# A change to a kernel

A Trainium2 kernel in Tile. Each change is traced through the code before it is run; then its result is given, and at the end why.

## The inputs

From the reference program:

~~~python
kernel_name = 'mk_conv_preact_d4_conv_nchw1024_54e504'
~~~

The reference program's inputs, by name, type and shape:

~~~text
x: float32 [1, 1024, 64, 64]
L0_conv_log_A: float32 [64]
L0_conv_dt_w: float32 [1, 64]
L0_conv_dt_b: float32 [1]
L0_conv_ln_w: float32 [64, 64]
L0_conv_ln_b: float32 [64, 64]
L1_conv_weight: float32 [1024, 1024]
L1_conv_bias: float32 [1024, 1]
L2_conv_in_proj_w: float32 [3072, 1024]
L2_conv_in_proj_b: float32 [3072]
L2_conv_dw_w: float32 [1024, 1, 3]
L2_conv_dw_b: float32 [1024]
L2_conv_dbc_w: float32 [34, 1024]
L2_conv_dbc_b: float32 [34]
L2_conv_A_log: float32 [2, 8]
L2_conv_Dparam: float32 [2]
L2_conv_mobius: float32 [2, 4]
L2_conv_out_proj_w: float32 [1024, 1024]
L2_conv_out_proj_b: float32 [1024]
L3_conv_weight: float32 [1024, 1024]
L3_conv_bias: float32 [1024, 1]
~~~

## The kernel

This version passes the check below. Parts that the changes do not touch are left out, as marked.

~~~python
from contextlib import ExitStack
import numpy as np
import concourse.bass as bass
import concourse.tile as tile
from concourse import mybir
from concourse._compat import with_exitstack
F32 = mybir.dt.float32
BF16 = mybir.dt.bfloat16
I32 = mybir.dt.int32
AF = mybir.ActivationFunctionType
ALU = mybir.AluOpType
AX = mybir.AxisListType
PSUM = bass.MemoryType.PSUM
DRAM = bass.MemoryType.DRAM
P = 128
C = 1024
HW = 64
N = HW * HW
CT = C // P
NB = 8
FB = N // NB
TPB = FB // P
NT = N // P
R = FB // HW
HEADS, S, DH = 2, 8, 512
NF = 1 + 2 * S
OI = 3 * C // P
FAR = 1e30
LC = P // HEADS
LT = LC - S
NK = -(-N // LT)
NF2 = 3 * HEADS * S
HS = HEADS * S
BW = 64 + NF2
MW = 66
NSPEC = HEADS * S + 1
W1, WX, WR, WG, WO, W3 = range(6)
NW = 3
KH = CT // 2
OG = 2
NG = KH // OG
NP = NB // 2
QB = FB // 2
QO = OG * P
SIDES = {"P1": (0, "b11"), "P2": (1, "b21"), "P6": (4, "t2"), "P7": (5, "t3"), "P5": (3, "t1"),
         "P4": (2, "t4"), "P3": (6, "b22")}
ORDER_A = ["P1", "P2", "P6", "P7", "P5", "P4", "P3"]
ORDER_B = ["P1", "P3", "P2", "P6", "P7", "P5", "P4"]
ORDER_C = ["P1", "P3", "P2", "P5", "P6", "P7", "P4"]
ORDER_D = ["P1", "P5", "P2", "P6", "P7", "P4", "P3"]
HN = N // 2
T0 = HN // P
TR = HW // 2
TW = HW // T0
CH = 2
NPIECE = T0 // 4
_PAR = [("b1", CT), ("bin", OI), ("dww", 3 * CT), ("dwb", CT), ("bout", CT), ("b3", CT),
        ("logA", 2), ("lnw", NT), ("lnb", NT), ("dtw", T0), ("dtb", 1),
        ("Alog", S), ("D", 1), ("mob", 4 * HEADS), ("dbcb", HEADS * NF)]
_CST = [("ident", P), ("fold", LC), ("same", P), ("upto", LC), ("far", LC), ("eye", LC), ("eye8", S),
        ("spec", NF2), ("from", 1), ("to", NK), ("group", P), ("row", P),
        ("gx", NT), ("gy", NT), ("flip", 7)]
def _columns(spec):
    at, out = 0, {}
    for name, n in spec:
        out[name] = slice(at, at + n)
        at += n
    return out, at
PAR, NPAR = _columns(_PAR)
CST, NCST = _columns(_CST)
@with_exitstack
def tile_net(ctx: ExitStack, tc: tile.TileContext, x, par_d, cst_d, w_d, w2_d, dbcw_d, out):
    nc = tc.nc
    const = ctx.enter_context(tc.tile_pool(name="const", bufs=1))
    psum = ctx.enter_context(tc.tile_pool(name="psum", bufs=2, space=PSUM))
    gemm = [None]
    def ps_tp(name):
        return psum.tile([P, FB], F32, tag="tp", name=name)
    dram = ctx.enter_context(tc.tile_pool(name="dram", bufs=1, space=DRAM))
    def ps_tile(tag, bufs, name):
        pool = psum if tag == "tp" else phase[0]
        return pool.tile([P, FB], F32, tag=tag, bufs=bufs, name=name)
    x0_d, x1_d, x2_d = (dram.tile([C, N], F32, name=f"x{i}_d") for i in range(3))
    s_d = [[[dram.tile([P, KH * OG * P], F32, name=f"s{m}_{g}_{i}_d") for i in range(4)]
            for g in range(NG)] for m in range(NW)]
    s2_d = {m: dram.tile([7, 7, P, 2 * QO], F32, name=f"s2_{m}_d") for m in (WG, WO, W3)}
    res_d = dram.tile([C, N], F32, name="res_d")
    tok_d = dram.tile([HEADS * N + NSPEC, DH + NF2], F32, name="tok_d")
    y_d = dram.tile([HEADS * N + P * NK, DH], F32, name="y_d")
    perm_d = dram.tile([HEADS * N, 1], I32, name="perm_d")
    cst = const.tile([P, NCST], F32, name="cst")
    nc.sync.dma_start(cst, cst_d)
    par = const.tile([P, NPAR], F32, name="par")
    nc.sync.dma_start(par, par_d)
    ident = cst[:, CST["ident"]]
    def pcol(name, i, rows=P):
        at = PAR[name].start + i
        return par[:rows, at : at + 1]
    X = [None] * NB
    places = [2, 3, 0, 1]
    def load(nb, d):
        at = places.pop(0)
        places.append(at)
        X[nb] = image[:, :, at * FB : (at + 1) * FB]
        nc.sync.dma_start(X[nb], d[:, nb * FB : (nb + 1) * FB].rearrange("(ct p) n -> p ct n", p=P))
    def save(nb, d):
        nc.scalar.dma_start(d[:, nb * FB : (nb + 1) * FB].rearrange("(ct p) n -> p ct n", p=P), X[nb])
    small = ctx.enter_context(tc.tile_pool(name="small", bufs=2))
    images = ExitStack()
    xpool = images.enter_context(tc.tile_pool(name="xres", bufs=1))
    image = xpool.tile([P, CT, HN], F32, name="image")
    E_ = mybir.EngineType
    stats = const.tile([P, CT, NB, 6], F32, name="stats")
    def take_stats(nb, ct):
        return nc.vector.bn_stats(stats[:, ct, nb, :], X[nb][:, ct, :])
    eps5 = const.tile([P, 1], F32, name="eps5")
    nc.vector.memset(eps5, 1e-5)
    exp_ln = nc.scalar.preload_act_table_set("natural_log_exp_and_others")
    def finish_of(steps):
        while True:
            try:
                next(steps)
            except StopIteration as stop:
                return stop.value
    def rsqrt(v, n, name, rows=P):
        r = small.tile([P, CT], F32, tag="rs_r", name=f"{name}_r")[:rows, :n]
        t = small.tile([P, CT], F32, tag="rs_t", name=f"{name}_t")[:rows, :n]
        nc.scalar.activation(r, v, AF.Ln)
        nc.scalar.activation(r, r, AF.Exp, scale=-0.5)
        yield
        nc.vector.tensor_tensor(t, r, r, ALU.mult)
        nc.vector.scalar_tensor_tensor(t, t, -0.5, v, ALU.mult, ALU.mult)
        nc.vector.scalar_tensor_tensor(r, t, 1.5, r, ALU.add, ALU.mult)
        return r
    def moments(name, tiles, some=None, mv=None):
        if mv is None:
            mv = small.tile([P, 2, CT], F32, tag="gn_mv", name=f"{name}_mv")
        for i in range(len(tiles)) if some is None else some:
            nc.vector.bn_aggr(mv[:, :, i], stats[:, tiles[i]].rearrange("p a b -> p (a b)"))
        n = len(tiles)
        return mv if some is not None else (mv[:, 0, :n], mv[:, 1, :n])
    def columns(tiles, norm, norms):
        for i, ct in enumerate(tiles):
            norms[ct] = tuple(v[:, i : i + 1] for v in norm)
    def norm_steps(name, mean, var, n=CT, layernorm=False, finer=False):
        def tile_(what):
            return small.tile([P, CT], F32, tag=f"gn_{what}", name=f"{name}_{what}")[:, :n]
# ... lines 148 to 170 left out
    src = const.tile([P, NK], I32, name="src")
    dst_ = const.tile([P, NK], I32, name="dst")
    nc.vector.tensor_copy(src, cst[:, CST["from"]].to_broadcast([P, NK]))
    nc.vector.tensor_copy(dst_, cst[:, CST["to"]])
    diag = const.tile([P, LC], F32, name="diag")
    nc.vector.tensor_scalar(diag, cst[:, CST["eye"]], pcol("D", 0), None, ALU.mult)
    with tc.tile_pool(name="spec", bufs=1) as sp:
        rows = sp.tile([NSPEC, DH + NF2], F32, name="spec")
# ... lines 179 to 181 left out
    sort_pool = tc.tile_pool(name="sort", bufs=1, side="right")
    sorts = sort_pool.__enter__()
    lines = [sorts.tile([HEADS * NT, 2, P], F32, name=f"lines{i}") for i in range(2)]
    turned_ = [sorts.tile([P, 2, HEADS * NT], F32, name=f"turned{i}") for i in range(2)]
    swap = [sorts.tile([P, 2, P // 2], F32, name=f"swap{i}") for i in range(2)]
    order_i = sorts.tile([HEADS * NT, P], I32, name="order_i")
    nc.gpsimd.iota(order_i, pattern=[[1, P]], base=0, channel_multiplier=P)
    def make_scores():
        gx, gy = cst[:, CST["gx"]], cst[:, CST["gy"]]
        m4 = par[:, PAR["mob"]].rearrange("p (h i) -> p h i", h=HEADS)
        det = small.tile([P, 2, HEADS], F32, tag="mb_det", name="mb_det")
        for i in range(2):
            nc.vector.tensor_tensor(det[:, i], m4[:, :, i], m4[:, :, 3 - i], ALU.mult)
        dd = small.tile([P, HEADS], F32, tag="mb_d", name="mb_d")
# ... lines 196 to 199 left out
        ms = small.tile([P, HEADS, 4], F32, tag="mb_ms", name="mb_ms")
        nc.vector.tensor_tensor(ms, m4, rs.unsqueeze(2).to_broadcast([P, HEADS, 4]), ALU.mult)
        def t(name):
            return small.tile([P, HEADS, NT], F32, tag=f"mb_{name}", name=f"mb_{name}", bufs=1)
        def tt(out, a, b, op):
            nc.vector.tensor_tensor(out, a, b, op)
        def m(i):
            return ms[:, :, i : i + 1].to_broadcast([P, HEADS, NT])
# ... lines 208 to 263 left out
            def two(x):
                v = x.rearrange("p (u s l) -> p u s l", s=2, l=2 ** bit)
                return v[:, :, 0], v[:, :, 1]
# ... lines 267 to 273 left out
            def like(x):
                return x.rearrange("p (u l) -> p u l", l=2 ** bit)
# ... lines 276 to 286 left out
        def negate(v):
            eng.tensor_scalar(v, v, -1.0, None, ALU.mult)
        def turn_over(t, new):
            rows, _, w = t.shape
            yield "turn"
            pt = ps_tp("sort")
            for c in range(2):
                nc.tensor.transpose(pt[:w, c * rows : (c + 1) * rows], t[:, c], ident[:rows, :rows])
            yield "take"
            nc.scalar.copy(new.rearrange("p c w -> p (c w)"), pt[:w, : 2 * rows])
# ... lines 297 to 334 left out
    def sort_on(quiet, n):
        while coming[0] is not None:
            was = coming[0]
            if was == "compare":
                if n == 0 or not quiet:
                    return
                n -= 1
            coming[0] = next(order, None)
            if was != "compare" or coming[0] != "compare":
                return
    def pause(n, first=None):
        yield first
        for _ in range(n - 1):
            yield
    def sum_weights(m, pool, dma, parts=2, lag=(0, 0)):
        half = KH * OG * P // parts
        for g, at in ((g, slice(i * half, (i + 1) * half)) for g in range(NG) for i in range(parts)):
            def t(name, src=None):
                w = pool.tile([P, half], F32, tag=f"s_{name}", name=f"s{m}_{g}_{name}_{at.start}", bufs=1)
                if src is not None:
                    dma.dma_start(w, src)
                return w
# ... lines 357 to 367 left out
    def sum_weights2(m, pool, dma, width=P, lag=(0, 0)):
        eng = nc.gpsimd
        def sub(out, a, b):
            eng.tensor_tensor(out, a, b, ALU.subtract)
        for c in range(2 * QO // width):
            at = slice(c * width, (c + 1) * width)
            w = pool.tile([P, 7, 4, width], F32, tag="s2", name=f"s2_{m}_{c}", bufs=1)
# ... lines 375 to 397 left out
    mean0 = const.tile([P, CT], F32, name="mean0")
    sum0 = const.tile([P, CT, 2 * NPIECE], F32, name="sum0")
    sq0 = const.tile([P, CT, 2 * NPIECE], F32, name="sq0")
    with tc.issue_after(exp_ln.ins), tc.tile_pool(name="l0x", bufs=2) as lx, \
            tc.tile_pool(name="l0x2", bufs=1) as lx2, \
            tc.tile_pool(name="wsum0", bufs=1, side="right") as wsum0, \
            tc.tile_pool(name="l0", bufs=2) as l0, tc.tile_pool(name="ps0", bufs=2, space=PSUM) as ps0, \
            tc.manual_schedule(engines={E_.DVE, E_.Activation, E_.Pool, E_.PE, E_.SP}):
        NU, NI = CT // CH * 2, CT // CH * 2 * NPIECE
        low = {}
        def half(u):
            c, h = divmod(u, 2)
            return image[:, c * CH : (c + 1) * CH, :] if h else low[c]
        def bring(u):
            c, h = divmod(u, 2)
            if h == 0:
                low[c] = (lx if c in (1, 2) else lx2).tile([P, CH, HN], F32, tag="low", name=f"low{c}")
            nc.sync.dma_start(half(u), x[c * CH * P : (c + 1) * CH * P, h * HN : (h + 1) * HN].rearrange(
                "(ct p) n -> p ct n", p=P))
        def keep(c):
            return nc.sync.dma_start(x0_d[c * CH * P : (c + 1) * CH * P, :HN].rearrange(
                "(ct p) n -> p ct n", p=P), low[c])
        for u in (0, 1, 2, 3, 4, 5, 7):
            bring(u)
        negA0 = const.tile([P, 2], F32, name="negA0")
        nc.scalar.activation(negA0, par[:, PAR["logA"]], AF.Exp)
        nc.vector.tensor_scalar_mul(negA0, negA0, -1.0)
        negA = const.tile([P, S], F32, name="negA")
        nc.scalar.activation(negA, par[:, PAR["Alog"]], AF.Exp)
        nc.vector.tensor_scalar_mul(negA, negA, -1.0)
        dtm = l0.tile([P, T0, P], F32, name="dtm", bufs=1)
        for t in range(T0):
            nc.gpsimd.tensor_scalar(dtm[:, t, :], cst[:, CST["row"]], pcol("dtw", t), None, ALU.mult)
        carry = l0.tile([P, 2, T0], F32, name="carry", bufs=1)
        nc.vector.memset(sum0, 0.0)
        nc.vector.memset(sq0, 0.0)
        nmean0 = l0.tile([P, CT], F32, name="nmean0", bufs=1)
        def unit_stats(u, some):
            c, h = divmod(u, 2)
            for j in some:
                k, i = divmod(j, 4)
                nc.vector.bn_stats(stats[:, c * CH + k, 4 * h + i, :], half(u)[:, k, i * FB : (i + 1) * FB])
        norms = {}
        def norm_chunk(c):
            at = slice(c * CH, (c + 1) * CH)
            mean, var = moments(f"gn0_{c}", range(c * CH, c * CH + CH))
            nc.vector.tensor_copy(mean0[:, at], mean)
            nc.vector.tensor_scalar_mul(nmean0[:, at], mean, -1.0)
            norms[c] = yield from norm_steps(f"gn0_{c}", mean, var, CH, layernorm=True)
        xn, XT, PD, A, dt, PB = {}, {}, {}, {}, {}, {}
        def normalize(n):
            u, j = divmod(n, 4)
            q, k = divmod(j, CH)
            scale, bias = norms[u // 2]
            xn[n] = l0.tile([P, 2, TR, HW // 4], F32, tag=f"xn{k}", name=f"xn{n}")
            part = half(u)[:, k, :].rearrange("p (r a g w) -> p a g r w", r=TR, a=2, g=2)[:, q]
            nc.scalar.activation(xn[n], part, AF.Identity, bias=bias[:, k : k + 1], scale=scale[:, k : k + 1])
        def tile_in(u, t, k):
            v = xn[4 * u + CH * (t // 8) + k].rearrange("p g r w -> p (g r w)")
            return v.rearrange("p (g b j) -> p g j b", g=2, j=4)[:, t // 4 % 2, t % 4]
        def turn_in(i, share, tag="tp"):
            u, g = divmod(i, NPIECE)
            XT[i] = l0.tile([P, 4, CH * P], F32, tag="xt", name=f"xt{i}", bufs=10)
            for b in range(2):
                pt = (psum if tag == "tp" else ps0).tile([P, FB], F32, tag=tag, name=f"xpt{i}_{b}")
# ... lines 463 to 474 left out
        def row_dt(i):
            u, g = divmod(i, NPIECE)
            if g == 0:
                PD[u] = ps0.tile([P, FB], F32, tag="pd", name=f"pd{u}")
            for j in range(4):
                t = 4 * g + j
                nc.tensor.matmul(PD[u][:, : CH * P], dtm[:, t, :], XT[i][:, j, :], start=(t == 0), stop=(t == T0 - 1))
        def decay(u, step):
            if step == 0:
                e = l0.tile([P, CH * P], F32, tag="e", name=f"e{u}", bufs=1)
                m = l0.tile([P, CH * P], F32, tag="m", name=f"m{u}", bufs=1)
# ... lines 486 to 494 left out
            else:
                A[u] = ps0.tile([P, FB], F32, tag="a", name=f"a{u}")
                nc.scalar.activation(A[u][:, : CH * P], dt[u][1], AF.Exp, scale=negA0[:, u % 2 : u % 2 + 1])
        def scan(i):
            u, g = divmod(i, NPIECE)
            c, h = divmod(u, 2)
            for j in range(4):
                xt = XT[i][:, j, :]
                t = 4 * g + j
                nc.vector.tensor_tensor_scan(xt, A[u][:, : CH * P], xt, carry[:, h, t : t + 1] if c else 0.0,
                                             ALU.mult, ALU.add)
        def hand_on(i):
            u, g = divmod(i, NPIECE)
            if u + 2 < NU:
                (nc.gpsimd if u > 1 else nc.vector).tensor_copy(
                    carry[:, u % 2, 4 * g : 4 * g + 4], XT[i][:, :, CH * P - 1])
        def turn_back(i):
            PB[i] = []
            for k in range(CH):
                pb = ps0.tile([P, FB], F32, tag="pb", name=f"pb{i}_{k}")
                for j in range(4):
                    nc.tensor.transpose(pb[:, j * P : (j + 1) * P], XT[i][:, j, k * P : (k + 1) * P], ident)
                PB[i].append(pb)
        def add_up(i):
            u, g = divmod(i, NPIECE)
            c, h = divmod(u, 2)
            for k in range(CH):
                part = half(u)[:, k, :].rearrange("p (r g q j) -> p g r q j", r=TR, g=4, q=4)[:, g]
                at = h * NPIECE + g
                ps = PB[i][k].rearrange("p (j r q) -> p r q j", j=4, r=TR)
                nc.vector.scalar_tensor_tensor(part, ps, 1.0, part, ALU.mult, ALU.add,
                                               accum_out=sum0[:, c * CH + k, at : at + 1])
        def squares(u, j, g=None):
            c, h = divmod(u, 2)
            k, q = divmod(j, 2)
            ct = c * CH + k
            junk = l0.tile([P, HN // 2], BF16, tag="junk", name=f"junk{u}_{j}_{g}", bufs=1)
            if g is None:
                part, at = half(u)[:, k, q * HN // 2 : (q + 1) * HN // 2], h * NPIECE + q
            else:
                part = half(u)[:, k, :].rearrange("p (r w) -> p r w", r=TR)[:, :, 16 * g : 16 * g + 16]
                at = h * NPIECE + g
                junk = junk[:, :FB].rearrange("p (r w) -> p r w", r=TR)
            nc.scalar.activation(junk, part, AF.Square, bias=nmean0[:, ct : ct + 1], accum_out=sq0[:, ct, at : at + 1])
        sums = (None for m in (W1, WX) for _ in sum_weights(m, wsum0, nc.gpsimd, lag=(1, 0)))
        LEAD = 7
        scores = make_scores()
        def score(n):
            for _ in range(n):
                next(scores, None)
# ... lines 545 to 548 left out
        for _ in range(3):
# ... lines 550 to 557 left out
        for _ in scores:
# ... lines 559 to 625 left out
        for _ in sums:
# ... lines 627 to 630 left out
        mean1 = const.tile([P, CT], F32, name="mean1")
        var1 = const.tile([P, CT], F32, name="var1")
        off = l0.tile([P, CT], F32, name="off", bufs=1)
# ... lines 634 to 639 left out
    for nb in range(NB // 2, NB):
        X[nb] = image[:, :, (nb - NB // 2) * FB : (nb - NB // 2 + 1) * FB]
    one_step = ExitStack()
    wpool = one_step.enter_context(tc.tile_pool(name="wts", bufs=5, reuse_waits="tile"))
    gemm.append(one_step.enter_context(tc.tile_pool(name="gemm", bufs=2, space=PSUM)))
    bpool = one_step.enter_context(tc.tile_pool(name="bsets", bufs=KH, reuse_waits="tile"))
    turn_ = [0]
    def b_tile(name, k, pair):
        return bpool.tile([P, FB], F32, tag=name, name=f"{name}_{pair}_{k}")
    def b_sets(B, make, first=False, eng=None):
        def plain(name, row, col, upto=KH):
            B.setdefault(name, [])
            for k in range(len(B[name]), upto):
                t = b_tile(name, k, B["name"])
                make(t, row * KH + k, col)
                B[name].append(t)
        def comb(name, one, two, ks, eng):
            if name not in B:
                B[name] = [b_tile(name, k, B["name"]) for k in range(KH)]
            for k in ks:
                eng.tensor_tensor(B[name][k], B[one][k], B[two][k], ALU.subtract)
# ... lines 661 to 679 left out
    def weights(m, g, i):
        w = wpool.tile([P, KH, OG * P], F32, tag="w", name=f"w{m}_{g}_{i}")
        d = w_d[m, g, (0, 1, 3)[i]] if i < 3 else s_d[m][g][i - 3]
        with tc.issue_after(last_keep.ins):
            nc.sync.dma_start(w, d.rearrange("p (k o) -> p k o", k=KH))
        return w
    def multiply(m, B, put, add, fine=False, begun=False):
        for g in range(NG):
            one, two = ("A", "B") if turn_[0] == 0 else ("B", "A")
            turn_[0] ^= 1
            def banks(tag, what):
                return [gemm[-1].tile([P, FB], F32, tag=tag, name=f"mm{what}_{m}_{B['name']}_{g}_{i}")
                        for i in range(OG)]
            def some(to, w, name, fresh, o, ks=range(KH)):
                for k in ks:
                    nc.tensor.matmul(to[o], w[:, k, o * P : (o + 1) * P], B[name][k],
                                     start=(fresh and k == 0), stop=(k == KH - 1), skip_group_check=True)
            def product(to, i, name, fresh):
                w = weights(m, g, i)
                for o in range(OG):
                    some(to, w, name, fresh, o)
                    if fine and o == 0:
                        yield True
            def out(fn, row, col, ps):
                for o in range(OG):
                    fn(row * KH + g * OG + o, col, ps[o])
            b = banks(two, 2)
            if begun and g == 0:
                a = banks(one, 1)
                wb, wa = weights(m, g, 1), weights(m, g, 0)
                for to, w, name, o, then in ((b, wb, "b21", 0, None), (b, wb, "b21", 1, True),
                                             (a, wa, "b11", 0, True), (a, wa, "b11", 1, "rest")):
                    some(to, w, name, True, o, range(2))
                    if then:
                        yield then
                for to, w, name, fn in ((b, wb, "b21", put), (a, wa, "b11", add)):
                    for o in range(OG):
                        some(to, w, name, True, o, range(2, KH))
                    out(fn, 0, 0, to)
                    yield
            else:
                yield from product(b, 1, "b21", True)
                out(put, 0, 0, b)
                yield
                a = banks(one, 1)
                yield from product(a, 0, "b11", True)
                out(add, 0, 0, a)
                yield
            b = banks(two, 3)
            yield from product(b, 6, "b22", True)
            out(put, 0, 1, b)
            yield
            yield from product(a, 4, "t2", False)
            out(put, 1, 0, a)
            yield
            b = banks(two, 7)
            yield from product(b, 5, "t3", True)
            out(put, 1, 1, b)
            yield
            yield from product(a, 3, "t1", False)
            out(add, 0, 1, a)
            out(add, 1, 1, a)
            yield
            yield from product(b, 2, "t4", False)
            out(add, 1, 0, b)
            yield
    last_B = [None]
    def run(pairs, mats, make, put, add, before=None, after=None, last_eng=None, fine=False, tell=False, B=None, begun=None):
        def sets(i):
            B = begun if begun and i == 0 else {"name": f"{mats[0]}_{pairs[i]}"}
            def steps():
                if before is not None:
                    before(pairs[i])
                yield from b_sets(B, lambda t, ct, col: make(t, ct, 2 * pairs[i] + col), first=(i == 0),
                                  eng=last_eng if i == len(pairs) - 1 else None)
            return B, steps()
        if B is None:
            B, steps = sets(0)
            for _ in range(5 if begun is None else 0):
                next(steps)
        else:
            steps = iter(())
        for i, pair in enumerate(pairs):
            late = steps
            nxt, steps = sets(i + 1) if i + 1 < len(pairs) else (None, iter(()))
            left = 7 * NG * len(mats)
            for m in mats:
                for half in multiply(m, B, lambda o, c, ps: put(m, o, 2 * pair + c, ps),
                                     lambda o, c, ps: add(m, o, 2 * pair + c, ps), fine, begun and i == 0):
                    if half:
                        yield True
                        if half == "rest":
                            for _ in range(5):
                                next(late)
                        continue
                    if tell:
                        yield False
                    left -= 1
                    next(steps if left < 5 else late, None)
                    yield
            if after is not None:
                after(pair)
            last_B[0], B = B, nxt
    def normed(norm):
        def make(t, ct, nb):
            scale, bias = norm[ct]
            nc.scalar.activation(t, X[nb][:, ct, :], AF.Identity, bias=bias, scale=scale)
        return make
    def pointwise(name, m, bias_name, order, src, dst):
        norm = {}
        columns(range(CT), finish_of(norm_steps(f"gn{name}", mean1, var1)), norm)
        def before(pair):
            for nb in (2 * pair, 2 * pair + 1):
                if X[nb] is None:
                    load(nb, src)
        def put(m, o, nb, ps):
            part = X[nb][:, o, :]
            nc.vector.scalar_tensor_tensor(part, ps, pcol(bias_name, o), part, ALU.add, ALU.add)
        def add(m, o, nb, ps):
            part = X[nb][:, o, :]
            nc.vector.tensor_tensor(part, ps, part, ALU.add)
            take_stats(nb, o)
        def after(pair):
            for nb in (2 * pair, 2 * pair + 1):
                save(nb, dst)
        yield from run(order, [m], normed(norm), put, add, before, after)
    sum_pool = tc.tile_pool(name="sums", bufs=1, side="right")
    sum1 = sum_pool.__enter__()
    def forget(pairs):
        for pair in pairs:
            X[2 * pair] = X[2 * pair + 1] = None
    EARLY, LATE = [0, 1], [2, 3]
    forget(EARLY)
    order = sort_work()
    coming[0] = next(order)
    norm2, last = {}, NP * NG * 7 - 1
    FIRST, SECOND = ([row * KH + g * OG + o for row in range(2) for o in range(OG)] for g in range(NG))
    sums = (busy for f in (sum_weights(WR, sum1, nc.scalar, lag=(1, 1)),
                               sum_weights2(WG, sum1, nc.scalar, lag=(1, 1))) for busy in f)
    with tc.manual_schedule(engines={E_.DVE, E_.PE, E_.Pool, E_.Activation}):
        for i, _ in enumerate(pointwise("l1", W1, "b1", [3, 2] + EARLY, x0_d, x1_d)):
            busy = next(sums, None) if i % 14 < 13 else None
            sort_on(not busy, (0, 0, 0, 0, 3, 2, 1, 2, 1, 3, 3, 3, 0, 0)[i % 14])
            if i == last - 6:
                chain = norm_steps("gn2a", *moments("gn2a", FIRST), len(FIRST), finer=True)
            elif last - 6 < i < last - 1:
                next(chain)
            elif i == last - 1:
                columns(FIRST, finish_of(chain), norm2)
                mv2 = moments("gn2b", SECOND, range(2))
                name = f"{WX}_{EARLY[0]}"
                begun = {"name": name, **{b: [b_tile(b, k, name) for k in range(2)] for b in ("b21", "b11")}}
                for b, row in (("b21", 1), ("b11", 0)):
                    for k in range(2):
                        normed(norm2)(begun[b][k], row * KH + k, 2 * EARLY[0])
        for _ in sums:
            pass
    sum_pool.__exit__(None, None, None)
    def before2(pair):
        for nb in (2 * pair, 2 * pair + 1):
            if X[nb] is None:
                load(nb, x1_d)
    rg_pool = tc.tile_pool(name="l2r", bufs=4)
    rg_pools = [rg_pool.__enter__()]
    part, silus = {}, []
    def put2b(m, o, nb, ps):
        part[o, nb] = rg_pools[-1].tile([P, FB], F32, tag="rg", name=f"rg{o}_{nb}")
        nc.scalar.copy(part[o, nb], ps)
    def add2b(m, o, nb, ps):
        r = part.pop((o, nb))
        nc.vector.tensor_tensor(r, ps, r, ALU.add)
        silus.append((o, nb, r))
    def activate(n, dma=nc.sync):
        for o, nb, r in silus[:n]:
            nc.scalar.activation(r, r, AF.Silu, bias=pcol("bin", CT + o))
        for o, nb, r in silus[:n]:
            dma.dma_start(res_d[o * P : (o + 1) * P, nb * FB : (nb + 1) * FB], r)
        del silus[:n]
    with tc.tile_pool(name="l2a", bufs=2) as pa, tc.tile_pool(name="l2a2", bufs=1) as pa2, \
            tc.tile_pool(name="ps2a", bufs=1, space=PSUM) as psa:
        NV = P + HEADS * NF
        both = pa.tile([P, CT, NV], F32, name="both", bufs=1)
        row = pa2.tile([P, 2 * TPB + 1, HEADS, NF2], F32, name="row", bufs=1)
        carry = pa.tile([P, CT, 2], F32, name="carry", bufs=1)
        end = pa.tile([P, CT], F32, name="end", bufs=1)
        xs, done, accs = {}, {}, {}
        dbcb = par[:, PAR["dbcb"]]
        def tok_rows(t0, q, n, c0, h):
            return tok_d[h * N + t0 : h * N + t0 + q * P, c0 : c0 + n].rearrange("(q p) c -> p q c", p=P)
        def conv(o, nb):
            side = nb % 2
            xo = xs[o]
            n = f"{o}_{nb}"
            cv = psa.tile([P, FB], F32, tag="cv", name=f"cvp{n}", bufs=2)
            if side == 1:
                nc.vector.tensor_copy(carry[:, o, :], xo[:, 2 * FB :])
            at = side * FB
            nc.scalar.activation(cv, xo[:, at : at + FB], AF.Identity, bias=pcol("dwb", o),
                                 scale=pcol("dww", 3 * o))
            for t in (1, 2):
                nc.vector.scalar_tensor_tensor(cv, xo[:, at + t : at + t + FB], pcol("dww", 3 * o + t), cv,
                                               ALU.mult, ALU.add)
            if nb == NB - 1:
                e = end[:, o : o + 1]
                nc.vector.tensor_scalar(e, xo[:, 2 * FB : 2 * FB + 1], pcol("dww", 3 * o), pcol("dwb", o),
                                        ALU.mult, ALU.add)
                nc.vector.scalar_tensor_tensor(e, xo[:, 2 * FB + 1 :], pcol("dww", 3 * o + 1), e,
                                               ALU.mult, ALU.add)
            return o, nb, cv
        def turn(o, nb, cv):
            pair, side = divmod(nb, 2)
            h, c0 = o // KH, (o % KH) * P
            t0 = nb * FB - 1
            n = f"{o}_{nb}"
            xt = pa.tile([P, TPB, NV], F32, tag="xt", name=f"l2xt{n}", bufs=3)
            for q0 in (0, 2):
                pt = ps_tp(f"l2pt{n}_{q0}")[:, : 2 * NV]
                for q in range(2):
                    nc.tensor.matmul(pt[:, q * NV : (q + 1) * NV], cv[:, (q0 + q) * P : (q0 + q + 1) * P],
                                     both[:, o, :], start=True, stop=True)
                nc.scalar.copy(xt[:, q0 : q0 + 2, :].rearrange("p q c -> p (q c)"), pt)
            if pair not in accs:
                accs[pair] = pa.tile([P, 2 * TPB + 1, HEADS * NF], F32, tag="acc", name=f"acc{pair}", bufs=2)
            acc = accs[pair][:, side * TPB : (side + 1) * TPB, :]
            old = acc if nb in done else dbcb.unsqueeze(1).to_broadcast([P, TPB, HEADS * NF])
            done[nb] = True
            nc.gpsimd.tensor_tensor(acc, xt[:, :, P:], old, ALU.add)
            xt = xt[:, :, :P]
            if nb == 0:
                nc.sync.dma_start(tok_d[h * N : h * N + P - 1, c0 : c0 + P], xt[1:, 0, :])
                nc.sync.dma_start(tok_rows(t0 + P, TPB - 1, P, c0, h), xt[:, 1:, :])
            else:
                nc.sync.dma_start(tok_rows(t0, TPB, P, c0, h), xt)
        def put2a(m, o, nb, ps):
            pair, side = divmod(nb, 2)
            if side == 0:
                xs[o] = pa.tile([P, 2 + 2 * FB], F32, tag="xs", name=f"xs{o}_{pair}", bufs=4)
                if pair == 0:
                    nc.vector.memset(xs[o][:, :2], 0.0)
                else:
                    nc.vector.tensor_copy(xs[o][:, :2], carry[:, o, :])
            nc.scalar.copy(xs[o][:, 2 + side * FB : 2 + (side + 1) * FB], ps)
        CONVS = 2
        have, ready, due, due2, due3, made = set(), [], [], [], [], []
        def add2a(m, o, nb, ps):
            pair, side = divmod(nb, 2)
            part = xs[o][:, 2 + side * FB : 2 + (side + 1) * FB]
            nc.vector.tensor_tensor(part, ps, part, ALU.add)
            nc.scalar.activation(part, part, AF.Silu, bias=pcol("bin", o))
            have.add((o, nb))
            if side == 0:
                ready.append((o, nb))
                if (o, nb + 1) in have:
                    ready.append((o, nb + 1))
            elif (o, nb - 1) in have:
                ready.append((o, nb))
        def follow():
            for c in due3:
                turn(*c)
            made[:] = [conv(*c) for c in due]
            due3[:] = due2
            due2[:] = []
            due[:] = ready[:CONVS]
            del ready[:CONVS]
        def follow_on():
            for o, nb, ps in made:
                cv = pa.tile([P, FB], F32, tag="cv", name=f"cv{o}_{nb}", bufs=4)
                nc.scalar.activation(cv, ps, AF.Silu)
                due2.append((o, nb, cv))
            made[:] = []
        def finish(pair):
            n = 2 * TPB
            yield
            acc = accs[pair].rearrange("p b (h f) -> p b h f", h=HEADS)
            if pair == NP - 1:
                nc.vector.memset(acc[:, n], 0.0)
                nc.scalar.activation(end, end, AF.Silu)
                pe = ps_tp("end_pt")
                nc.tensor.transpose(pe[:CT, :P], end, ident)
                et = pa.tile([CT, P], F32, name="end_t", bufs=1)
                nc.scalar.copy(et, pe[:CT, :P])
                for h in range(HEADS):
                    nc.sync.dma_start(tok_d[h * N + N - 1 : h * N + N, :DH].rearrange("a (b c) -> (a b) c", c=P),
                                      et[h * KH : (h + 1) * KH, :])
                pz = ps_tp("end_dbc")
                for o in range(CT):
                    nc.tensor.matmul(pz[:1, : HEADS * NF], end[:, o : o + 1], both[:, o, P:], start=(o == 0), stop=(o == CT - 1))
                nc.vector.tensor_tensor(accs[pair][:1, n], pz[:1, : HEADS * NF], dbcb[:1], ALU.add)
                n += 1
            def t(name):
                w = pa.tile([P, 2 * TPB + 1, HEADS], F32, tag=f"sp_{name}", name=f"sp_{name}{pair}", bufs=1)
                return w[:, :n]
            f = acc[:, :n]
            v, m, e, u, d = t("v"), t("m"), t("e"), t("u"), t("d")
            nc.vector.tensor_copy(v, f[:, :, :, 0])
            nc.vector.tensor_scalar(m, v, 0.0, None, ALU.max)
            nc.scalar.activation(e, v, AF.Abs)
            nc.scalar.activation(e, e, AF.Exp, scale=-1.0)
            nc.vector.tensor_scalar(u, e, 1.0, None, ALU.add)
            nc.vector.tensor_scalar(d, u, -1.0, None, ALU.add)
            nc.vector.tensor_tensor(d, e, d, ALU.subtract)
            nc.vector.reciprocal(v, u)
            nc.vector.tensor_tensor(d, d, v, ALU.mult)
            nc.scalar.activation(u, u, AF.Ln)
            nc.vector.tensor_tensor(u, u, d, ALU.add)
            nc.vector.tensor_tensor(u, u, m, ALU.add)
            nc.vector.tensor_copy(row[:, :n, :, HS], u)
            t0 = pair * 2 * FB - 1
            for h in range(HEADS):
                nc.vector.tensor_tensor(row[:, :n, h, h * S : (h + 1) * S], f[:, :, h, 1 : 1 + S],
                                        u[:, :, h].unsqueeze(2).to_broadcast([P, n, S]), ALU.mult)
                c0 = (2 * HEADS + h) * S
                nc.vector.tensor_copy(row[:, :n, h, c0 : c0 + S], f[:, :, h, 1 + S :])
                if pair == 0:
                    nc.sync.dma_start(tok_d[h * N : h * N + P - 1, DH:], row[1:, 0, h, :])
                    nc.sync.dma_start(tok_rows(t0 + P, 2 * TPB - 1, NF2, DH, h), row[:, 1 : 2 * TPB, h, :])
                else:
                    nc.sync.dma_start(tok_rows(t0, 2 * TPB, NF2, DH, h), row[:, : 2 * TPB, h, :])
                if n > 2 * TPB:
                    nc.sync.dma_start(tok_d[h * N + N - 1 : h * N + N, DH:], row[:1, 2 * TPB, h, :])
        forget(LATE)
        with tc.manual_schedule(engines={E_.DVE, E_.PE, E_.Pool, E_.Activation}):
            nc.sync.dma_start(both[:, :, P:], dbcw_d)
            nc.gpsimd.tensor_copy(both[:, :, :P], ident.unsqueeze(1).to_broadcast([P, CT, P]))
            nc.gpsimd.memset(row, 0.0)
            ends, i, chain = iter(()), -1, None
            for half in run(EARLY + LATE, [WX], normed(norm2), put2a, add2a, before2,
                            last_eng=nc.vector, fine=True, tell=True, begun=begun):
                if len(norm2) < CT:
                    n = len(SECOND)
                    if chain is None:
                        moments("gn2b", SECOND, range(2, 4), mv2)
                        chain = norm_steps("gn2b", mv2[:, 0, :n], mv2[:, 1, :n], n, finer=True)
                        turns = 0
                    turns += 1
                    if turns < 3:
                        next(chain), next(chain)
                    else:
                        columns(SECOND, finish_of(chain), norm2)
                if half:
                    if coming[0] == "take":
                        sort_on(True, 0)
                    if due3:
                        turn(*due3.pop(0))
                elif half is False:
                    turned = bool(due3)
                    follow()
                    follow_on()
                if half is not None:
                    continue
                i += 1
                if i > 14 and i % 14 == 4:
                    ends = finish(i // 14 - 1)
                next(ends, None)
                if coming[0] != "turn" or not turned:
                    sort_on(True, (0, 0, 0, 1, 3, 1, 0, 2, 0, 2, 3, 3, 0, 0)[i % 14])
            while coming[0] is not None:
                sort_on(True, 1)
            forget(EARLY)
            units = run([3, 2] + EARLY, [WR], normed(norm2), put2b, add2b, before2, fine=True, B=last_B[0])
            total, first, given = NP * 2 * NG * 7, 11, 0
            def next_units(upto):
                nonlocal given
                if given < upto:
                    given += 1
                    next(units, None)
            while ready or due or due2 or due3:
                follow()
                next_units(8)
                follow_on()
                next_units(8)
                activate(len(silus))
            for _ in finish(NP - 1):
                pass
    sort_pool.__exit__(None, None, None)
    with tc.tile_pool(name="l2r2", bufs=6) as prg, tc.tile_pool(name="l2g", bufs=6) as pgat, tc.tile_pool(name="l2b", bufs=2) as pb, tc.tile_pool(name="l2h", bufs=1) as ph, \
            tc.tile_pool(name="ps2b", bufs=1, space=PSUM) as psb:
        rg_pools.append(prg)
        G2 = [ph.tile([P, P], F32, name=f"G{i}") for i in range(2)]
        B2 = [(ph.tile([MW, P], F32, name=f"bts{i}"), ph.tile([MW, S, LC], F32, name=f"cd{i}"))
              for i in range(2)]
        for g in (*G2, *B2[0], *B2[1]):
            nc.gpsimd.memset(g, 0.0)
        eye8 = cst[: HEADS * S, CST["eye8"]]
        turn = cst[:, CST["ident"].start : CST["fold"].stop]
        rows, decay_, steps_ = {}, {}, {}
        def gather(k):
            rows[k] = g = pgat.tile([P, DH + NF2], F32, tag="g", name=f"g{k}")
            nc.gpsimd.indirect_dma_start(
                out=g[:, :], out_offset=None, in_=tok_d[:, :],
                in_offset=bass.IndirectOffsetOnAxis(ap=src[:, k : k + 1], axis=0),
            )
        def step_sums(k):
            steps_[k] = ds = pb.tile([P, LC], F32, tag="ds", name=f"ds{k}")
            nc.scalar.activation(ds, cst[:, CST["upto"]], AF.Identity, scale=rows[k][:, DH + HS : DH + HS + 1])
        def turn_rows(k):
            pr = ps_tp(f"pr{k}")
            R, BC, D = pr[:, :LC], pr[:BW, LC : LC + P + LC], pr[:, 2 * LC + P : 3 * LC + P]
            nc.tensor.matmul(BC, rows[k][:, DH + NF2 - BW :], turn, start=True, stop=True)
            nc.tensor.matmul(R, cst[:, CST["same"]], steps_.pop(k), start=True, stop=True)
            return R, BC, D
        def spread_decay(k, R, BC, D):
            bts, cd = B2[k % 2]
            nc.vector.tensor_copy(bts[:HS], BC[64 : 64 + HS, :P])
            cj = pb.tile([P, 1], F32, tag="cj", name=f"cj{k}")
            nc.vector.scalar_tensor_tensor(D, R, 1.0, cst[:, CST["eye"]], ALU.mult, ALU.mult,
                                           accum_out=cj)
            nc.vector.scalar_tensor_tensor(D, R, cj, cst[:, CST["far"]], ALU.subtract, ALU.max)
            E = decay_[k] = pb.tile([P, S, LC], F32, tag="E", name=f"E{k}")
            nc.vector.tensor_tensor(E, D.unsqueeze(1).to_broadcast([P, S, LC]),
                                    negA.unsqueeze(2).to_broadcast([P, S, LC]), ALU.mult)
            nc.vector.tensor_tensor(cd[:HS], BC[64 + 2 * HS : 64 + 3 * HS, P:].unsqueeze(1).to_broadcast([HS, S, LC]),
                                    eye8.unsqueeze(2).to_broadcast([HS, S, LC]), ALU.mult)
        def cross(k):
            bts, cd = B2[k % 2]
            pg = psb.tile([P, FB], F32, tag="g", name=f"pg{k}")
            nc.tensor.matmul(pg, bts, cd.rearrange("p s t -> p (s t)"), start=True, stop=True)
            return pg
        def weigh(k, pg):
            E = decay_.pop(k)
            Ef = E.rearrange("p s t -> p (s t)")
            nc.vector.tensor_tensor(Ef, Ef, pg, ALU.mult)
            K = pg[:, :LC]
            nc.vector.tensor_reduce(K, E.rearrange("p s t -> p t s"), AX.X, ALU.add)
            for h in range(HEADS):
                at = slice(h * LC, (h + 1) * LC)
                nc.vector.tensor_tensor(G2[k % 2][at, at], K[at], diag[at], ALU.add)
        def apply(k):
            py = psb.tile([P, FB], F32, tag="y", name=f"py{k}")
            nc.tensor.matmul(py, G2[k % 2], rows.pop(k)[:, :DH], start=True, stop=True)
            if k + 1 < NK:
                for h in range(HEADS):
                    nc.scalar.copy(rows[k + 1][h * LC : h * LC + S, :DH], py[h * LC : h * LC + S])
            y = pb.tile([P, DH], F32, tag="y", name=f"y{k}")
            nc.scalar.copy(y, py)
            return y
        def scatter(k, y):
            nc.gpsimd.indirect_dma_start(
                out=y_d[:, :], out_offset=bass.IndirectOffsetOnAxis(ap=dst_[:, k : k + 1], axis=0),
                in_=y[:, :], in_offset=None,
            )
        sums = (None for m in (WO, W3) for _ in sum_weights2(m, ph, nc.sync, 64, lag=(1, None)))
        pgs = {}
        with tc.manual_schedule(engines={E_.DVE, E_.PE, E_.Pool, E_.Activation}):
            while given < first:
                next_units(total)
            for k in range(5):
                gather(k)
            step_sums(0)
            for k in range(-1, NK + 1):
                upto = first + (k + 2) * (total - first) // (NK + 2)
                turned = turn_rows(k + 1) if k + 1 < NK else None
                if k > 0:
                    weigh(k - 1, pgs.pop(k - 1))
                if turned is not None:
                    spread_decay(k + 1, *turned)
                if k + 2 < NK:
                    step_sums(k + 2)
                next_units(upto)
                y = apply(k - 1) if k > 0 else None
                if 0 <= k < NK:
                    pgs[k] = cross(k)
                if k + 1 < NK:
                    nc.scalar.activation(decay_[k + 1], decay_[k + 1], AF.Exp)
                if y is not None:
                    scatter(k - 1, y)
                if 4 < k + 5 < NK:
                    gather(k + 5)
                next_units(upto)
                if given // 2 % 14 != 12:
                    next(sums, None)
                if len(silus) > 3:
                    activate(4)
            while given < total:
                next_units(total)
            next(units, None)
            while silus:
                activate(4, nc.gpsimd)
            for _ in sums:
                pass
    rg_pool.__exit__(None, None, None)
    one_step.close()
    images.close()
    wq = ctx.enter_context(tc.tile_pool(name="wq", bufs=10, reuse_waits="tile"))
    xq = ctx.enter_context(tc.tile_pool(name="xq", bufs=4, reuse_waits="tile"))
    bq = ctx.enter_context(tc.tile_pool(name="bq", bufs=13, reuse_waits="tile"))
    tq = ctx.enter_context(tc.tile_pool(name="tq", bufs=2, reuse_waits="tile"))
    yq = ctx.enter_context(tc.tile_pool(name="yq", bufs=2, reuse_waits="tile"))
    pq = ctx.enter_context(tc.tile_pool(name="pq", bufs=2, space=PSUM))
    JOB, HALVES = 49, {"C": (0, 0), "Q": (1, 1), "V": (1, 0)}
    def two_steps(jobs, norm2):
        kinds = [kind for kind, _, _ in jobs]
        turning = kinds.index("last")
        orders = [ORDER_B if kind == "out" else ORDER_A for kind in kinds]
        orders[turning - 1 : turning + 1] = ORDER_C, ORDER_D
        norm3 = {}
        at = {}
        held = {}
        inner = {}
        bank = {}
        def then(slot, f):
            at.setdefault(slot, []).append(f)
        def tile_of(j, name):
            if (j, name) not in held:
                held[j, name] = bq.tile([P, KH, FB], F32, tag="b", name=f"q{name}_{jobs[j][1]}_{jobs[j][2]}")
            return held[j, name]
        def piece(t, row, col):
            return t[:, 2 * row : 2 * row + 2, col * QB : (col + 1) * QB]
        def rows_of(d, row, nb, k0=0, n=KH):
            r0 = (row * KH + k0) * P
            return d[r0 : r0 + n * P, nb * FB : (nb + 1) * FB].rearrange("(k p) n -> p k n", p=P)
        def fetch(d, pair, row, col, key):
            held[key] = t = xq.tile([P, KH, FB], F32, tag="x", name="x" + "_".join(map(str, key)))
            (nc.scalar if key[0] else nc.sync).dma_start(t, rows_of(d, row, 2 * pair + col))
        def less(eng, to, a, b):
            eng.tensor_tensor(to, a, b, ALU.subtract)
        def fill(j, name, row, col, k):
            scale, bias = (norm3 if kinds[j] == "last" else norm2)[row * KH + k]
            nc.scalar.activation(tile_of(j, name)[:, k], held[j, "x", name][:, k], AF.Identity,
                                 bias=bias, scale=scale)
        def comb(j, to, a, b, k):
            less(nc.vector, tile_of(j, to)[:, k], tile_of(j, a)[:, k], tile_of(j, b)[:, k])
        def inner_sum(j, name, i):
            if i == 0:
                for r in range(2):
                    for c in range(2):
                        inner[j, name, f"b{r + 1}{c + 1}"] = piece(tile_of(j, name), r, c)
            t = f"t{i + 1}"
            inner[j, name, t] = tq.tile([P, 2, QB], F32, tag=t, name=f"{t}_{name}_{jobs[j][1]}_{jobs[j][2]}")
            a, b = (("b12", "b11"), ("b22", "t1"), ("t2", "b11"), ("b21", "t2"))[i]
            less(nc.gpsimd, inner[j, name, t], inner[j, name, a], inner[j, name, b])
        def gate(j, name, row, col, k, step):
            m, pair = jobs[j][1:]
            c = tile_of(j, name)
            if step == 0:
                nc.scalar.activation(c[:, k], c[:, k], AF.Silu, bias=pcol("bin", (m - WX) * CT + row * KH + k))
                nc.scalar.activation(c[:, k], c[:, k], AF.Silu)
            elif step == 1:
# ... lines 1218 to 1224 left out
        def load_y(j, name, row, col):
            held[j, "y", name] = t = yq.tile([P, TPB, DH], F32, tag="y", name=f"yq{jobs[j][2]}_{name}")
            nb = 2 * jobs[j][2] + col
            nc.scalar.dma_start(t, y_d[row * N + nb * FB : row * N + (nb + 1) * FB, :].rearrange(
                "(q p) c -> p q c", p=P))
        def quarter_stats(t, row, nb, k):
            nc.vector.bn_stats(stats[:, row * KH + k, nb, :], t[:, k])
# ... lines 1232 to 1234 left out
                def begin(row=row, steps=steps):
                    nc.scalar.preload_act_table_set("natural_log_exp_and_others")
                    steps[0] = norm_steps(f"gn3_{row}", *moments(f"gn3_{row}", range(row * KH, row * KH + KH)), KH, finer=True)
                def go_on(steps=steps):
                    next(steps[0])
                def end(row=row, steps=steps):
                    columns(range(row * KH, row * KH + KH), finish_of(steps[0]), norm3)
# ... lines 1242 to 1251 left out
            def on(slot, f, *a):
                then(s0 + slot, lambda: f(*a))
# ... lines 1254 to 1276 left out
            def alias(to, old):
                held[j, to] = tile_of(j, old)
# ... lines 1279 to 1285 left out
            def add_in(eng, to, a, row, col):
                x, y = piece(tile_of(j, to), row, col), piece(tile_of(j, a), row, col)
                eng.tensor_tensor(x, x, y, ALU.add)
# ... lines 1289 to 1310 left out
                def hand_over():
                    for new, old in (("b11", "C"), ("b21", "V"), ("b12", "Z"), ("b22", "Q")):
                        held[j + 1, new] = tile_of(j, old)
# ... lines 1314 to 1333 left out
                    def one(name=name, nb=nb, row=row, k=k, o=o):
                        c = tile_of(j, name)[:, k]
                        if kind == "last":
                            x = held[j, "x", name][:, k]
                            nc.vector.scalar_tensor_tensor(c, c, pcol("b3", o), x, ALU.add, ALU.add)
                            return
                        nc.scalar.activation(c, c, AF.Silu, bias=pcol("bout", o))
                        if quick:
                            nc.vector.tensor_tensor(c, c, held[j, "x", name][:, k], ALU.add)
                            quarter_stats(tile_of(j, name), row, nb, k)
# ... lines 1344 to 1348 left out
                def take_image(name=name, nb=nb, row=row, k=0):
                    nc.gpsimd.dma_start(tile_of(j, name)[:, k : k + 2], rows_of(x1_d, row, nb, k, 2), accum_op=ALU.add)
                def keep(name=name, nb=nb, row=row):
                    nc.scalar.dma_start(rows_of(x2_d, row, nb), tile_of(j, name))
# ... lines 1353 to 1384 left out
        def product(j, outer, name):
            _, m, pair = jobs[j]
            (a, block), (b, operand) = SIDES[outer], SIDES[name]
            w = wq.tile([P, 2, QO], F32, tag="w", name=f"wq{m}_{pair}_{outer}{name}")
# ... lines 1389 to 1396 left out
            if new:
                bank[j, outer, tag] = pq.tile([P, OG, QB], F32, tag=tag, name=f"q{m}_{pair}_{outer}{name}")
# ... lines 1399 to 1412 left out
        for slot in range(min(at), max(max(at), end + 6) + 1):
# ... lines 1414 to 1425 left out
def _side():
    i = np.arange(HW)
    r = np.float64(np.float32(1) / np.float32(HW - 1))
    t = (i * r).astype(np.float32)
    a = (1 - t.astype(np.float64)).astype(np.float32)
    lin = (i * r - a.astype(np.float64)).astype(np.float32)
    lin[-1] = 1
    return lin
def _constants():
# ... lines 1435 to 1445 left out
    c[: HEADS * S, CST["eye8"]] = np.tile(np.eye(S), (HEADS, 1))
# ... lines 1447 to 1456 left out
    c[:, CST["gx"]] = np.tile(lin, HW).reshape(NT, P).T
    c[:, CST["gy"]] = np.repeat(lin, HW).reshape(NT, P).T
    return c
_OUT = (1, C, HW, HW)
def kernel(**inputs):
# ... lines 1462 to 1464 left out
    def cols(a):
        return a.reshape(-1, P).T
    def rows(a):
        return np.broadcast_to(a.reshape(1, -1), (P, a.size))
# ... lines 1469 to 1475 left out
    def pixels(a):
        return a.reshape(2, TR, 4, 4, 4).transpose(1, 3, 0, 2, 4).reshape(P, 2 * T0)
# ... lines 1478 to 1480 left out
    par[:, PAR["dtw"]] = np.tile(g["L0_conv_dt_w"].reshape(4, TW, 4).transpose(1, 0, 2).reshape(TW, T0), (TR, 1))
# ... lines 1482 to 1486 left out
    def halves(w):
        v = w.reshape(2, NG, OG * P, 2, KH, P)
        return v.transpose(1, 0, 3, 5, 4, 2).reshape(NG, 4, P, KH * OG * P)
    def quarters(w):
        v = w.reshape(2, 2, QO, 2, 2, 2, P)
        return v.transpose(0, 3, 1, 4, 6, 5, 2).reshape(16, P, 2 * QO)
# ... lines 1493 to 1503 left out
    args = [nc.dram_tensor(k, v.shape, F32, kind="ExternalInput").ap() for k, v in arrays.items()]
    out = nc.dram_tensor("out_0_dram", (C, N), F32, kind="ExternalOutput").ap()
# ... lines 1506 to 1510 left out
~~~

## The check

Each version is built for the chip and then run in the instruction-level simulator with its race detector on. The run must end, and the outputs must be finite and agree with the reference within bounds. A version can fail by a data race, a semaphore race, a deadlock, NaN or inf, wrong values, a read of memory that it has not written, or a refusal by the build. The simulator fills memory that was never written with NaN and refuses most reads of bytes that still belong to an earlier tile. Tile gives a tile its slot at its first write; tiles of one tag take their slots in the order in which the code first writes them, while other ready work may be reordered; a deadlock over slots is found when the kernel is built.

## Change 1, to the kernel above

~~~diff
--- before.py
+++ after.py
@@ -843,7 +843,9 @@
     rg_pools = [rg_pool.__enter__()]
     part, silus = {}, []
     def put2b(m, o, nb, ps):
-        part[o, nb] = rg_pools[-1].tile([P, FB], F32, tag="rg", name=f"rg{o}_{nb}")
+        at = rg_pools.pop(0)
+        rg_pools.append(at)
+        part[o, nb] = at.tile([P, FB], F32, tag="rg", name=f"rg{o}_{nb}")
         nc.scalar.copy(part[o, nb], ps)
     def add2b(m, o, nb, ps):
         r = part.pop((o, nb))
@@ -1054,7 +1056,7 @@
     sort_pool.__exit__(None, None, None)
     with tc.tile_pool(name="l2r2", bufs=6) as prg, tc.tile_pool(name="l2g", bufs=6) as pgat, tc.tile_pool(name="l2b", bufs=2) as pb, tc.tile_pool(name="l2h", bufs=1) as ph, \
             tc.tile_pool(name="ps2b", bufs=1, space=PSUM) as psb:
-        rg_pools.append(prg)
+        rg_pools[:] = [rg_pools[0]] * 4 + [prg] * 6
         G2 = [ph.tile([P, P], F32, name=f"G{i}") for i in range(2)]
         B2 = [(ph.tile([MW, P], F32, name=f"bts{i}"), ph.tile([MW, S, LC], F32, name=f"cd{i}"))
               for i in range(2)]
~~~

### Trace

1. The diff, hunk by hunk.
   - `put2b`: the pool is now taken by `rg_pools.pop(0)` and appended again, instead of `rg_pools[-1]`. Tag "rg", a [P, FB] F32 SBUF tile and its `nc.scalar.copy` are unchanged.
   - Second phase: `rg_pools.append(prg)` becomes `rg_pools[:] = [rg_pools[0]] * 4 + [prg] * 6`. Pool "l2r" has bufs=4 and "l2r2" has bufs=6. No size, PSUM bank or shape changes.

2. List handling. In the l2a phase the list holds one pool, so pop and append give back that pool. At the assignment, `rg_pools[0]` is still `rg_pool`, open until `rg_pool.__exit__` after the phase. The names are good, and both pools' tiles are ordinary F32 SBUF tiles for ScalarE, VectorE and DMA. What moves is which slots the first tiles of the second phase take: four from l2r, then six from l2r2.

3. How many tiles does l2r hold when the second phase starts? `next_units` advances `units` at most once per call, and the drain loop calls it twice per trip with limit 8. The trips need counting. At the last pair's g=1, product t1 adds (0,1), which puts 2 entries in `ready`; that follow moves them to `due`. Product t4 adds (1,0), and both columns become ready, giving 4 entries. Its follow convolves the t1 pair (A1), takes 2 of the four (A2) into `due` and leaves 2 (A3) in `ready`; follow_on puts A1 in `due2`.
   - Trip 1: due3=A1, due2=A2, due=A3.
   - Trip 2: A1 turned, due3=A2, due2=A3.
   - Trip 3: A2 turned, due3=A3.
   - Trip 4: A3 turned, all empty.
   Four trips give `given` = 8.

4. What do 8 units contain? `fine=True` makes two yields per product, and `begun` is None, so the order is b21, b11, b22, t2, t3, t1, t4.
   - Unit 2: b21 puts #0, #1.
   - Unit 4: b11 adds into them, so `silus` has 2.
   - Trip 2 ends with `activate(len(silus))`: silu, then DMA to `res_d`. #0 and #1 can be released.
   - Unit 6: b22 puts #2, #3 at column 1.
   - Unit 8: t2 puts #4, #5 at (1,0), in the slots of #0, #1.
   The four l2r slots then hold #2, #3, #4, #5, each still in `part`, with adds not yet issued.

5. Second phase, `while given < first` with first=11: units 9, 10, 11. Unit 10 runs `out(put, 1, 1, b)` for t3, which writes #6 and #7. Before the change these came from the empty prg. Now the first four list entries are l2r, so #6 needs a slot of #2 to #5.

6. Can any of the four be freed before the copy into #6?
   - #2, #3 (row 0, column 1) are read by `out(add, 0, 1, a)` after product t1, which is unit 12. Their silu and DMA come from `activate`, reached only once `len(silus) > 3` in the k loop.
   - #4, #5 (row 1, column 0) are read by `out(add, 1, 0, b)` after t4, unit 14, and activated later still.
   The copy into #6 is on ScalarE at unit 10. The silu on #2 is also on ScalarE, later in the code, and the block is under `manual_schedule` with `E_.Activation` among its engines, so that order is held. The Trainium skill's PSUM page states that ScalarE's queue is strict FIFO. Even if PE and DVE could run ahead through t1 and its add, the silu would still stand behind the copy. The copy waits for a release that needs that silu: a closed cycle.

7. Could reordering or an earlier activate break it? `activate` is not called between unit 8 and unit 10: the drain loop has ended with `silus` empty, and between them stand `finish(NP - 1)` and gathers. An earlier silu would have no finished sum to read. No schedule frees a slot.

8. Steady rotation, briefly. With ten entries, the list comes back to the same entry after ten tiles, and eight puts make one g, so later trips would have more room than six slots gave. The transition is the one bad place. Readers of each tile go through `part` and `silus`, so no stale reference appears, and slot reuse is tracked as before. Left-out lines of sum_weights2 do not use this tag's tiles by any printed argument.

9. Weighing. Race, space and value suspicions find no support; the slot cycle at tiles #6 and #7 holds on every schedule and is met while slots are assigned. The forecast is a deadlock found at build time, on tag "rg" of pool "l2r".

Verdict before the run: it deadlocks (chance of passing: 4 in 100).

### Result

The version deadlocked.

~~~text
DeadlockException: Deadlock detected!
Tile rg4_7_6671 (needed by I-6672, InstTensorCopy from kernel.py::849) is waiting for a slot of tag 'rg' of pool 'l2r' (bufs=4); all of that tag's slots are held by rg0_7_6541, rg1_7_6543, rg4_6_6577, rg5_6_6579.
Tile w2_1_4_7033 (needed by I-7034, InstDMACopy from kernel.py::684) is waiting for a slot of tag 'w' of pool 'wts' (bufs=5); all of that tag's slots are held by w2_0_2_6749, w2_0_3_6675, w2_1_0_6881, w2_1_1_6825, w2_1_6_6972.
Tile s2_4_1_6903 (needed by I-6904, InstDMACopy from kernel.py::376) is waiting for a slot of tag 's2' of pool 'l2h' (bufs=1); all of that tag's slots are held by s2_4_0_6724.
If the tiles on a line above must be live at the same time, raise bufs= for their tag or give some of them another tag.
  line 1508, in kernel: with tile.TileContext(nc) as tc:
~~~

## Trying a fix

Steps 3 to 6 hold. rg4_7 is #6, the `put` of t3 in unit 10. Its slot of tag 'rg' in 'l2r' (bufs=4) is held by rg0_7, rg1_7, rg4_6 and rg5_6, which are #2 to #5. The rotation must start with the six empty `prg` slots.

~~~diff
--- before.py
+++ after.py
@@ -1057,5 +1057,5 @@
     with tc.tile_pool(name="l2r2", bufs=6) as prg, tc.tile_pool(name="l2g", bufs=6) as pgat, tc.tile_pool(name="l2b", bufs=2) as pb, tc.tile_pool(name="l2h", bufs=1) as ph, \
             tc.tile_pool(name="ps2b", bufs=1, space=PSUM) as psb:
-        rg_pools[:] = [rg_pools[0]] * 4 + [prg] * 6
+        rg_pools[:] = [prg] * 6 + [rg_pools[0]] * 4
         G2 = [ph.tile([P, P], F32, name=f"G{i}") for i in range(2)]
         B2 = [(ph.tile([MW, P], F32, name=f"bts{i}"), ph.tile([MW, S, LC], F32, name=f"cd{i}"))
~~~

Tiles #6 to #11 take empty `prg` slots. #12 and #13 come in unit 22, #14 and #15 in unit 24; by then `activate(4)` has issued #2, #3, #6, #7 after unit 12 and #4, #5, #8, #9 after unit 18, so l2r can be released. Later, each tile ten back is activated before its successor's copy. No space is added. The remaining risk is an order in left-out lines; the waits on 'wts' and 's2' look like followers of the first. Chance of passing: 93 in 100.

The patched version passed the check.

The run shows that starting with the six `prg` slots removes the cycle: the version builds and passes in the simulator, and it was not run on a chip. The try's "must start with the six empty `prg` slots" is stricter than the fault asks. Only #6 and #7 are written before any of #2 to #5 can be activated, so these two have to stay out of l2r; a start with fewer `prg` entries was not run. The ten-entry rotation stays; only its starting point moves, so the patch cures the fault and adds no order of its own. The waits on 'wts' and 's2' are gone as well, which bears out their reading as followers. No printed line shows another place to mend.

## Why change 1 failed

The rule, from the message and the code, is that a tile waits for a slot of its own tag and pool: free slots in another pool do not help. Before the change `rg_pools[-1]` became `prg` as soon as the second phase began, so the first copies there found empty slots while the l2r tiles still waited for their sums.

On a chip. The build stops while the instructions are being ordered, so no program exists and nothing reaches a chip.

The trace in hindsight. Steps 3 to 6 decided it and hold: four trips, eight units, four live tiles, and a copy that stands ahead of the silus on ScalarE.

Step 7 has a false detail: "between them stand `finish(NP - 1)` and gathers". The `gather(k)` calls come after the `while given < first` loop, so none stands between units 8 and 10; the conclusion holds.

The result agrees with the conclusion of step 7: the build found no free slot for #6. The waits on 'wts' and 's2' were not foreseen; the patched version, which leaves those tiles alone, passed. Step 8 called the transition the one bad place, and the patched version, which changes the starting order alone, agrees. Its remark on left-out lines of sum_weights2 was not needed for the finding.

To carry over. When a change alters which pool the next tiles of a rotation come from, list the tiles still live in that pool at the switch, and check that a slot for each next tile can be freed without waiting for that tile's first write. The last uses of the old tile whose slot is to be freed may stand on any engine, but none of them may depend on that write, for example through data or through the fixed order of an engine.
